# A change to a kernel

A Trainium2 kernel in raw Bass. Each change is traced through the code before it is run; then its result is given, and at the end why.

## The inputs

The reference program's inputs, by name, type and shape:

~~~text
x: float32 [4, 256, 256]
itok_BxS_13_99985: int32 [4, 256]
ctx_2048: float32 [4, 256, 256]
L0_ffn_Wg: float32 [8, 256]
L0_ffn_W1: float32 [8, 176, 256]
L0_ffn_W2: float32 [8, 176, 256]
L0_ffn_W3: float32 [8, 256, 176]
~~~

## The kernel

This version passes the check below.

~~~python
from contextlib import ExitStack
import concourse.bass as bass
from concourse import mybir
from concourse.alu_op_type import AluOpType as ALU
F32 = mybir.dt.float32
F32R = mybir.dt.float32r
I32 = mybir.dt.int32
U32 = mybir.dt.uint32
ACT = mybir.ActivationFunctionType
P = 128
TOKENS, D = 1024, 256
TILES = TOKENS // P
HALF_TILES = TILES // 2
HALF = HALF_TILES * P
KD = D // P
VOCAB, EXPERTS1, FF1 = 12500, 4, 256
EXPERTS2, FF2 = 8, 176
CHUNKS = (EXPERTS1 * FF1 // P, EXPERTS2 * FF2 // P)
ROWS = (P // EXPERTS1, P // EXPERTS2)
UP_COLS = (KD * P, 2 * KD * P)
PIECE = tuple(n + D for n in UP_COLS)
EPS = 1e-5
PER_EXPERT = VOCAB // EXPERTS1
LAG = 3
BUFFERS = 3
DVE_TILES = 2
RING = 5
WARM = 24
STEPS = [(b, h, c) for b in range(2) for h in range(2) for c in range(CHUNKS[b])]
FIRST = {(b, h): STEPS.index((b, h, 0)) for b in range(2) for h in range(2)}
LAST = {(b, h): FIRST[b, h] + CHUNKS[b] - 1 for b in range(2) for h in range(2)}
NSTEPS = len(STEPS)
WAYS = ((0, 1), (1, 0), (1, 1))
WAY_START = {(0, 1): 0, (1, 0): LAST[0, 0] + 1, (1, 1): LAST[0, 1] + 1}
STAGES = {
    "sum": (None, 1, 2),
    "statistics": (None, 2, 3),
    "inverse_deviation": (1, 3, 4),
    "normalise": (4, 3, 4),
    "transpose_tokens": ((7, 0), (6, 0), (6, 1)),
    "tokens_hi": (7, 5, 6),
    "tokens_lo": (6, 4, 6),
    "scores": (None, (7, 0), (7, 0)),
    "score_rows": (None, 7, 7),
    "transpose_scores": (None, (8, 0), (8, 0)),
    "best_two": (None, 7, 8),
    "tanh": (None, 7, 8),
    "softmax": (None, 7, 8),
    "transpose_gates": ((3, 0), (9, 0), (10, 1)),
    "gates_out": (2, 8, 9),
}
FIRST_PIECES = 4
SPLIT_AT = {1: ((0, 4), (0, 5)), 2: ((0, 6),), 3: ((0, 7),)}
SPLIT_AT |= {q: ((1, c),) for c, q in enumerate((6, 8, 10, 14))}
SPLIT_AT |= {FIRST[1, 0] + c - 4: ((1, c),) for c in range(4, CHUNKS[1])}
VECTOR_LO = ((0, 0), (0, 5), (0, 6), (0, 7))
LATE_LO = (1, 3)
ROUTER_STEP = 10
def due(stage, q, slot=None):
    found = []
    for way, at in zip(WAYS, STAGES[stage]):
        if at is not None and at == ((q - WAY_START[way]) if slot is None else (q - WAY_START[way], slot)):
            found.append(way)
    return found
C_IDENT, C_IOTA = 0, P
CONSTS = P + EXPERTS2
def ffn_moe(nc, x, token_ids, weights1, weights2, router, consts, out):
    x_v = x.rearrange("(p t) d -> p t d", t=TILES)
    out_v = out.rearrange("(p t) d -> p t d", t=TILES)
    ctx = ExitStack()
    with ctx:
        def sb(name, shape, dt=F32):
            return ctx.enter_context(nc.sbuf_tensor(name, shape, dt))
        def sem(name):
            return ctx.enter_context(nc.semaphore(name))
        x_sb = sb("x_sb", [P, TILES, D])
        x2_sb = sb("x2_sb", [P, TILES, D])
        norm = sb("norm", [P, HALF_TILES, D])
        out_sb = x_sb
        ids_sb = sb("ids_sb", [P, TILES], I32)
        consts_sb = sb("consts_sb", [P, CONSTS])
        router_raw = sb("router_raw", [P, KD, EXPERTS2])
        router_hl = sb("router_hl", [P, KD, 2, EXPERTS2], F32R)
        raw = sb("raw", [P, RING, PIECE[1]])
        warm_sb = sb("warm_sb", [P, HALF], mybir.dt.bfloat16)
        w_hi = (sb("w_hi1", [P, CHUNKS[0], PIECE[0]], F32R), sb("w_hi2", [P, CHUNKS[1], PIECE[1]], F32R))
        w_lo = (sb("w_lo1", [P, CHUNKS[0], PIECE[0]], F32R), sb("w_lo2", [P, CHUNKS[1], PIECE[1]], F32R))
        hT_hi = sb("hT_hi", [P, 2, KD, HALF], F32R)
        hT_lo = sb("hT_lo", [P, 2, KD, HALF], F32R)
        gate = sb("gate", [P, 2, HALF])
        gate_rows = sb("gate_rows", [P, TILES, P])
        silu = sb("silu", [P, BUFFERS, HALF])
        gated = sb("gated", [P, BUFFERS, HALF])
        act = sb("act", [P, BUFFERS, HALF])
        act_hi = sb("act_hi", [P, BUFFERS, HALF], F32R)
        act_lo = sb("act_lo", [P, BUFFERS, HALF], F32R)
        reached = sb("reached", [P, EXPERTS1 + 1, TILES])
        one_hot = sb("one_hot", [P, EXPERTS1, TILES])
        stats = sb("stats", [P, TILES, 6])
        mv = sb("mv", [P, TILES, 2])
        var = sb("var", [P, TILES])
        rstd = sb("rstd", [P, TILES])
        shift = sb("shift", [P, TILES])
        minus_mean = sb("minus_mean", [P, TILES])
        minus_half = sb("minus_half", [P, TILES])
        score_part = sb("score_part", [P, HALF_TILES, EXPERTS2])
        score = sb("score", [P, HALF_TILES, EXPERTS2])
        top = sb("top", [P, HALF_TILES, 8])
        top_i = sb("top_i", [P, HALF_TILES, 8], U32)
        score_rows = sb("score_rows", [2 * EXPERTS2, HALF])
        gap = sb("gap", [P, HALF_TILES])
        th = sb("th", [P, HALF_TILES])
        prob = sb("prob", [P, 2, HALF_TILES])
        pick = sb("pick", [P, 2, HALF_TILES, EXPERTS2])
        w_tok = sb("w_tok", [P, HALF_TILES, EXPERTS2])
        z = [ctx.enter_context(nc.psum_tensor(f"z{i}", [P, HALF], F32)) for i in range(4)]
        y = [[ctx.enter_context(nc.psum_tensor(f"y{h}{i}", [P, 2 * D], F32)) for i in range(2)] for h in range(2)]
        x_in = [sem(f"x_in{i}") for i in range(TILES // 2)]
        ids_in, consts_in, router_in = sem("ids_in"), sem("consts_in"), sem("router_in")
        w_in = [[sem(f"w_in{b}_{c}") for c in range(CHUNKS[b])] for b in range(2)]
        w_hi_done, w_lo_pool, w_lo_vector = sem("w_hi_done"), sem("w_lo_pool"), sem("w_lo_vector")
        router_hi_done, router_lo_done = sem("router_hi_done"), sem("router_lo_done")
        reached_done, one_hot_done, gate_rows_done = sem("reached_done"), sem("one_hot_done"), sem("gate_rows_done")
        gate_T, gate_done = sem("gate_T"), sem("gate_done")
        var_done, rstd_done = sem("var_done"), sem("rstd_done")
        norm_done, norm_T = sem("norm_done"), sem("norm_T")
        shift_done, norm_act = sem("shift_done"), sem("norm_act")
        hT_hi_done, hT_lo_done = sem("hT_hi_done"), sem("hT_lo_done")
        scored, score_rows_done, scores_T = sem("scored"), sem("score_rows_done"), sem("scores_T")
        gap_done, th_done = sem("gap_done"), sem("th_done")
        up_done, silu_done, gated_done, act_done = sem("up_done"), sem("silu_done"), sem("gated_done"), sem("act_done")
        act_hi_done, act_lo_done = sem("act_hi_done"), sem("act_lo_done")
        down_done, last_tiles, tile_ready = sem("down_done"), sem("last_tiles"), sem("tile_ready")
        warm_in, x2_done, out_ready, stored = sem("warm_in"), sem("x2_done"), sem("out_ready"), sem("stored")
        vector_chain = sem("vector_chain")
        block = ctx.enter_context(nc.Block())
        ident = consts_sb[:, C_IDENT:C_IDENT + P]
        iota = consts_sb[:, C_IOTA:C_IOTA + EXPERTS2]
        def piece_no(b, c):
            return b * CHUNKS[0] + c + 1
        def wait_lo(engine, b, c):
            vector = [p for p in VECTOR_LO if p <= (b, c)]
            if (b, c) in VECTOR_LO:
                engine.wait_ge(w_lo_vector, len(vector))
            else:
                engine.wait_ge(w_lo_pool, piece_no(b, c) - len(vector))
        def raw_piece(b, c):
            return raw[:, (piece_no(b, c) - 1) % RING, 0:PIECE[b]]
        def ln_no(b, h):
            return 2 * b + h
        LN_PARTS = ((0, range(0, 2)), (0, range(2, 4)), (1, range(4, 8)), (2, range(0, 4)), (3, range(4, 8)))
        def ln_part_no(n, t):
            return [i for i, (m, tiles) in enumerate(LN_PARTS) if m == n and t in tiles][0] + 1
        def gate_bank(b, h):
            return y[1][h] if b == 0 else y[h][0]
        def z_banks(q):
            return [z[q % 4]] if STEPS[q][0] == 0 else z[2 * (q % 2):2 * (q % 2) + 2]
        def tiles_of(h):
            return range(h * HALF_TILES, (h + 1) * HALF_TILES)
        @block.sync
        def _(sp):
            def load_piece(b, c):
                if piece_no(b, c) > RING:
                    n = piece_no(b, c) - RING - 1
                    wait_lo(sp, *((0, n) if n < CHUNKS[0] else (1, n - CHUNKS[0])))
                sp.dma_start(raw_piece(b, c), (weights1, weights2)[b][:, c, :]).then_inc(w_in[b][c], 16)
            def load_x(i):
                sp.dma_start(x_sb[:, 2 * i:2 * i + 2, :], x_v[:, 2 * i:2 * i + 2, :]).then_inc(x_in[i], 16)
            load_x(0)
            load_x(1)
            sp.dma_start(consts_sb[:], consts).then_inc(consts_in, 16)
            for c in range(3):
                load_piece(0, c)
            load_x(2)
            load_x(3)
            for c in range(3, CHUNKS[0]):
                load_piece(0, c)
            sp.dma_start(router_raw[:], router).then_inc(router_in, 16)
            for c in range(CHUNKS[1]):
                load_piece(1, c)
            for pair in range(TILES // 4):
                sp.wait_ge(out_ready, pair + 1)
                tiles = slice(2 * pair, 2 * pair + 2)
                sp.dma_start(out_v[:, tiles, :], out_sb[:, tiles, :]).then_inc(stored, 16)
            for i in (0, 2):
                t = HALF_TILES + i
                sp.wait_ge(tile_ready, i + 1)
                sp.dma_start(out_v[:, t, :], out_sb[:, t, :]).then_inc(stored, 16)
            sp.wait_ge(stored, 16 * (TILES // 4 + HALF_TILES))
        @block.gpsimd
        def _(pool):
            def weight_lo(b, c):
                pool.wait_ge(w_hi_done, piece_no(b, c))
                nc.gpsimd.tensor_tensor(w_lo[b][:, c, :], raw_piece(b, c), w_hi[b][:, c, :].bitcast(F32),
                                        ALU.subtract).then_inc(w_lo_pool, 1)
            def inverse_deviation(b, h):
                for part, (n, tiles) in enumerate(LN_PARTS):
                    if n == ln_no(b, h):
                        pool.wait_ge(var_done, part + 1)
                        cols = slice(tiles.start, tiles.stop)
                        nc.gpsimd.tensor_tensor(rstd[:, cols], var[:, cols], minus_half[:, cols], ALU.pow)\
                            .then_inc(rstd_done, 1)
            def scaled_mean(b, h):
                pool.wait_ge(rstd_done, ln_part_no(ln_no(b, h), h * HALF_TILES))
                cols = slice(h * HALF_TILES + DVE_TILES, (h + 1) * HALF_TILES)
                nc.gpsimd.tensor_tensor(shift[:, cols], minus_mean[:, cols], rstd[:, cols], ALU.mult).then_inc(shift_done, 1)
            nc.gpsimd.memset(minus_half[:], -0.5).then_inc(reached_done, 1)
            nc.gpsimd.memset(reached[:, 0, :], 1.0).then_inc(reached_done, 1)
            nc.gpsimd.memset(reached[:, EXPERTS1, :], 0.0).then_inc(reached_done, 1)
            pool.wait_ge(ids_in, 16)
            for e in range(1, EXPERTS1):
                nc.gpsimd.tensor_scalar(reached[:, e, :], ids_sb[:], float(e * PER_EXPERT), None, ALU.is_ge)\
                    .then_inc(reached_done, 1)
            pool.wait_ge(reached_done, EXPERTS1 + 2)
            nc.gpsimd.tensor_tensor(one_hot[:], reached[:, 0:EXPERTS1, :], reached[:, 1:, :], ALU.subtract)\
                .then_inc(one_hot_done, 1)
            inverse_deviation(0, 0)
            pool.wait_ge(w_lo_vector, 1)
            for c in range(FIRST_PIECES):
                if (0, c) not in VECTOR_LO:
                    weight_lo(0, c)
            for q, (b, h, c) in enumerate(STEPS):
                if b == 0:
                    pool.wait_ge(silu_done, q + 1)
                    if q >= BUFFERS:
                        pool.wait_ge(act_done, q - BUFFERS + 1)
                    if c == 0:
                        pool.wait_ge(gate_done, ln_no(b, h) + 1)
                    nc.gpsimd.tensor_tensor(gated[:, q % BUFFERS, :], silu[:, q % BUFFERS, :], gate[:, h, :], ALU.mult)\
                        .then_inc(gated_done, 1)
                for bb, hh in due("inverse_deviation", q):
                    inverse_deviation(bb, hh)
                    scaled_mean(bb, hh)
                if LATE_LO in SPLIT_AT.get(q - 1, ()):
                    weight_lo(*LATE_LO)
                for piece in SPLIT_AT.get(q, ()):
                    if piece not in VECTOR_LO and piece != LATE_LO:
                        weight_lo(*piece)
        @block.scalar
        def _(act_e):
            def weight_hi(b, c):
                act_e.wait_ge(w_in[b][c], 16)
                nc.scalar.copy(w_hi[b][:, c, :], raw_piece(b, c)).then_inc(w_hi_done, 1)
            def tokens_hi(b, h):
                for k in range(KD):
                    act_e.wait_ge(norm_T, KD * ln_no(b, h) + k + 1)
                    if b == 1 and k == 0:
                        act_e.wait_ge(up_done, LAST[0, h] + 1)
                    nc.scalar.copy(hT_hi[:, h, k, :], y[h][k][:]).then_inc(hT_hi_done, 1)
            def normalise_rest(b, h, src):
                act_e.wait_ge(shift_done, ln_no(b, h))
                act_e.wait_ge(rstd_done, ln_part_no(ln_no(b, h), h * HALF_TILES))
                act_e.wait_ge(norm_T, KD * ln_no(b, h))
                for i in range(DVE_TILES, HALF_TILES):
                    t = h * HALF_TILES + i
                    nc.scalar.activation(norm[:, i, :], src[:, t, :], ACT.Identity, bias=shift[:, t:t + 1],
                                         scale=rstd[:, t:t + 1]).then_inc(norm_act, 1)
            def gates_out(b, h):
                act_e.wait_ge(gate_T, ln_no(b, h) + 1)
                if b == 1:
                    act_e.wait_ge(gated_done, LAST[0, h] + 1)
                nc.scalar.copy(gate[:, h, :], gate_bank(b, h)[:]).then_inc(gate_done, 1)
            def round_act(q):
                act_e.wait_ge(act_done, q + 1)
                if q >= BUFFERS:
                    act_e.wait_ge(down_done, q - BUFFERS + 1)
                nc.scalar.copy(act_hi[:, q % BUFFERS, :], act[:, q % BUFFERS, :]).then_inc(act_hi_done, 1)
            def spread_gates(h):
                t0 = h * HALF_TILES
                rows = gate_rows[:, t0:t0 + HALF_TILES, :].rearrange("p t (e r) -> p t e r", r=ROWS[0])
                picks = one_hot[:, :, t0:t0 + HALF_TILES].rearrange("p e t -> p t e").unsqueeze(3)
                nc.scalar.copy(rows, picks.to_broadcast([P, HALF_TILES, EXPERTS1, ROWS[0]]))\
                    .then_inc(gate_rows_done, 1)
            act_e.dma_start(ids_sb[:], token_ids).then_inc(ids_in, 16)
            nc.scalar.preload_act_table(ACT.Silu)
            weight_hi(0, 0)
            act_e.wait_ge(one_hot_done, 1)
            spread_gates(0)
            weight_hi(0, 1)
            weight_hi(0, 2)
            tokens_hi(0, 0)
            weight_hi(0, 3)
            gates_out(0, 0)
            spread_gates(1)
            for q, (b, h, c) in enumerate(STEPS):
                act_e.wait_ge(up_done, q + 1)
                if q >= BUFFERS:
                    act_e.wait_ge(act_done, q - BUFFERS + 1)
                nc.scalar.activation(silu[:, q % BUFFERS, :], z_banks(q)[0][:], ACT.Silu).then_inc(silu_done, 1)
                first_tokens = [way for way in due("tokens_hi", q) if way != (1, 1)]
                for way in first_tokens:
                    tokens_hi(*way)
                if q >= 1:
                    round_act(q - 1)
                if q == ROUTER_STEP:
                    act_e.wait_ge(router_in, 16)
                    nc.scalar.copy(router_hl[:, :, 0, :], router_raw[:]).then_inc(router_hi_done, 1)
                if not first_tokens:
                    for way in due("tokens_hi", q):
                        tokens_hi(*way)
                for _, hh in due("score_rows", q):
                    act_e.wait_ge(scored, hh + 1)
                    nc.scalar.copy(score_rows[:], y[hh][0][0:2 * EXPERTS2, :]).then_inc(score_rows_done, 1)
                for _, hh in due("tanh", q):
                    act_e.wait_ge(gap_done, hh + 1)
                    nc.scalar.activation(th[:], gap[:], ACT.Tanh, scale=0.5).then_inc(th_done, 1)
                for way in due("gates_out", q):
                    gates_out(*way)
                for piece in SPLIT_AT.get(q, ()):
                    weight_hi(*piece)
                for bb, hh in due("normalise", q):
                    normalise_rest(bb, hh, (x_sb, x2_sb)[bb])
            round_act(NSTEPS - 1)
            for i in (1, 3):
                t = HALF_TILES + i
                act_e.wait_ge(tile_ready, i + 1)
                act_e.dma_start(out_v[:, t, :], out_sb[:, t, :]).then_inc(stored, 16)
        @block.vector
        def _(dve):
            chain = [0]
            def link(ins):
                chain[0] += 1
                ins.then_inc(vector_chain, 1)
                dve.wait_ge(vector_chain, chain[0])
            def statistics(b, h, src):
                for n, tiles in LN_PARTS:
                    if n == ln_no(b, h):
                        for t in tiles:
                            if b == 0 and t % 2 == 0:
                                dve.wait_ge(x_in[t // 2], 16)
                            last = nc.vector.bn_stats(stats[:, t, :], src[:, t, :])
                        link(last)
                        for t in tiles:
                            last = nc.vector.bn_aggr(mv[:, t, :], stats[:, t, :])
                        link(last)
                        cols = slice(tiles.start, tiles.stop)
                        if ln_no(b, h):
                            nc.vector.tensor_scalar(minus_mean[:, cols], mv[:, cols, 0], -1.0, None, ALU.mult)
                        nc.vector.tensor_scalar(var[:, cols], mv[:, cols, 1], EPS, None, ALU.add).then_inc(var_done, 1)
            def normalise(b, h, src):
                if ln_no(b, h):
                    dve.wait_ge(norm_T, KD * ln_no(b, h))
                for i, t in list(enumerate(tiles_of(h)))[:DVE_TILES if ln_no(b, h) else HALF_TILES]:
                    dve.wait_ge(rstd_done, ln_part_no(ln_no(b, h), t))
                    nc.vector.tensor_scalar(norm[:, i, :], src[:, t, :], mv[:, t, 0:1], rstd[:, t:t + 1],
                                            ALU.subtract, ALU.mult).then_inc(norm_done, 1)
            def tokens_lo(b, h):
                for k in range(KD):
                    dve.wait_ge(hT_hi_done, KD * ln_no(b, h) + k + 1)
                    nc.vector.tensor_tensor(hT_lo[:, h, k, :], y[h][k][:], hT_hi[:, h, k, :].bitcast(F32),
                                            ALU.subtract).then_inc(hT_lo_done, 1)
            def add_bank(h, i, src, dst, done):
                t = h * HALF_TILES + 2 * i
                nc.vector.tensor_tensor(dst[:, t:t + 2, :].rearrange("p t d -> p (t d)"), y[h][i][:],
                                        src[:, t:t + 2, :].rearrange("p t d -> p (t d)"), ALU.add).then_inc(done, 1)
            def add_block(b, h, src, dst, done):
                dve.wait_ge(down_done, LAST[b, h] + 1)
                for i in range(2):
                    add_bank(h, i, src, dst, done)
            def best_two(h):
                dve.wait_ge(scores_T, h + 1)
                sc = y[h][1][:, 0:HALF_TILES * 2 * EXPERTS2].rearrange("p (t a e) -> p t a e", a=2, e=EXPERTS2)
                link(nc.vector.tensor_copy(score_part[:], sc[:, :, 1, :]))
                link(nc.vector.tensor_tensor(score[:], sc[:, :, 0, :], score_part[:], ALU.add))
                for i in range(HALF_TILES):
                    last = nc.vector.max(top[:, i, :], score[:, i, :])
                link(last)
                for i in range(HALF_TILES):
                    last = nc.vector.max_index(top_i[:, i, :], top[:, i, :], score[:, i, :])
                link(last)
                nc.vector.tensor_tensor(gap[:], top[:, :, 1], top[:, :, 0], ALU.subtract).then_inc(gap_done, 1)
                for j in range(2):
                    last = nc.vector.tensor_tensor(
                        pick[:, j, :, :], iota.unsqueeze(1).to_broadcast([P, HALF_TILES, EXPERTS2]),
                        top_i[:, :, j:j + 1].to_broadcast([P, HALF_TILES, EXPERTS2]), ALU.is_equal)
                link(last)
            def softmax_gates(h):
                dve.wait_ge(th_done, h + 1)
                for j, s in enumerate((-0.5, 0.5)):
                    last = nc.vector.tensor_scalar(prob[:, j, :], th[:], s, 0.5, ALU.mult, ALU.add)
                link(last)
                for j in range(2):
                    last = nc.vector.tensor_tensor(
                        pick[:, j, :, :], pick[:, j, :, :],
                        prob[:, j, :].unsqueeze(2).to_broadcast([P, HALF_TILES, EXPERTS2]), ALU.mult)
                link(last)
                link(nc.vector.tensor_tensor(w_tok[:], pick[:, 0, :, :], pick[:, 1, :, :], ALU.add))
                for i, t in enumerate(tiles_of(h)):
                    nc.vector.tensor_copy(gate_rows[:, t, :].rearrange("p (e r) -> p e r", r=ROWS[1]),
                                          w_tok[:, i, :].unsqueeze(2).to_broadcast([P, EXPERTS2, ROWS[1]]))\
                        .then_inc(gate_rows_done, 1)
            def act_low(q):
                dve.wait_ge(act_hi_done, q + 1)
                if q >= BUFFERS:
                    dve.wait_ge(down_done, q - BUFFERS + 1)
                i = q % BUFFERS
                nc.vector.tensor_tensor(act_lo[:, i, :], act[:, i, :], act_hi[:, i, :].bitcast(F32), ALU.subtract)\
                    .then_inc(act_lo_done, 1)
            def weight_lo(b, c):
                dve.wait_ge(w_hi_done, piece_no(b, c))
                nc.vector.tensor_tensor(w_lo[b][:, c, :], raw_piece(b, c), w_hi[b][:, c, :].bitcast(F32),
                                        ALU.subtract).then_inc(w_lo_vector, 1)
            nc.vector.memset(warm_sb[:], 0.0).then_inc(warm_in, 1)
            statistics(0, 0, x_sb)
            normalise(0, 0, x_sb)
            for c in range(FIRST_PIECES):
                if (0, c) in VECTOR_LO:
                    weight_lo(0, c)
            tokens_lo(0, 0)
            statistics(0, 1, x_sb)
            for q, (b, h, c) in enumerate(STEPS):
                i = q % BUFFERS
                if b == 1:
                    dve.wait_ge(up_done, q + 1)
                    if c == 0:
                        dve.wait_ge(gate_done, ln_no(b, h) + 1)
                    nc.vector.tensor_tensor(gated[:, i, :], gate[:, h, :], z_banks(q)[1][:], ALU.mult)\
                        .then_inc(gated_done, 1)
                if q >= 1:
                    act_low(q - 1)
                dve.wait_ge(gated_done, q + 1)
                if b == 1:
                    dve.wait_ge(silu_done, q + 1)
                factor = z_banks(q)[0][:] if b == 0 else silu[:, i, :]
                nc.vector.tensor_tensor(act[:, i, :], gated[:, i, :], factor, ALU.mult).then_inc(act_done, 1)
                for piece in SPLIT_AT.get(q, ()):
                    if piece in VECTOR_LO:
                        weight_lo(*piece)
                if q == ROUTER_STEP:
                    dve.wait_ge(router_hi_done, 1)
                    nc.vector.tensor_tensor(router_hl[:, :, 1, :], router_raw[:], router_hl[:, :, 0, :].bitcast(F32),
                                            ALU.subtract).then_inc(router_lo_done, 1)
                for _, hh in due("sum", q):
                    add_block(0, hh, x_sb, x2_sb, x2_done)
                for _, hh in due("statistics", q):
                    dve.wait_ge(x2_done, 2 * hh + 2)
                    statistics(1, hh, x2_sb)
                for bb, hh in due("normalise", q):
                    normalise(bb, hh, (x_sb, x2_sb)[bb])
                for way in due("tokens_lo", q):
                    tokens_lo(*way)
                for _, hh in due("best_two", q):
                    best_two(hh)
                for _, hh in due("softmax", q):
                    softmax_gates(hh)
                if q == LAST[1, 0] + LAG + 1:
                    add_block(1, 0, x2_sb, out_sb, out_ready)
            act_low(NSTEPS - 1)
            for i in range(HALF_TILES):
                t = HALF_TILES + i
                dve.wait_ge(last_tiles, 2 * (i // 2) + 2)
                nc.vector.tensor_tensor(out_sb[:, t, :], y[1][i // 2][:, (i % 2) * D:(i % 2 + 1) * D], x2_sb[:, t, :],
                                        ALU.add).then_inc(tile_ready, 1)
        @block.tensor
        def _(pe):
            def transpose_gates(b, h, bank):
                for i, t in enumerate(tiles_of(h)):
                    pe.wait_ge(gate_rows_done, h + 1 if b == 0 else 2 + t + 1)
                    last = nc.tensor.transpose(bank[:, i * P:(i + 1) * P], gate_rows[:, t, :], ident)
                last.then_inc(gate_T, 1)
            def transpose_tokens(b, h):
                for k in range(KD):
                    for i in range(HALF_TILES):
                        n = ln_no(b, h)
                        if n == 0:
                            pe.wait_ge(norm_done, i + 1)
                        elif i < DVE_TILES:
                            pe.wait_ge(norm_done, HALF_TILES + DVE_TILES * (n - 1) + i + 1)
                        else:
                            pe.wait_ge(norm_act, (HALF_TILES - DVE_TILES) * (n - 1) + i - DVE_TILES + 1)
                        last = nc.tensor.transpose(y[h][k][:, i * P:(i + 1) * P], norm[:, i, k * P:(k + 1) * P], ident)
                    last.then_inc(norm_T, 1)
            def route_scores(h):
                pe.wait_ge(hT_hi_done, KD * ln_no(1, h) + KD)
                pe.wait_ge(router_lo_done, 1)
                pe.wait_ge(hT_lo_done, KD * ln_no(1, h) + 1)
                for k in range(KD):
                    nc.tensor.matmul(y[h][0][0:2 * EXPERTS2, :], router_hl[:, k, :, :].rearrange("p a e -> p (a e)"),
                                     hT_hi[:, h, k, :], start=(k == 0), stop=False, skip_group_check=True)
                pe.wait_ge(hT_lo_done, KD * ln_no(1, h) + KD)
                for k in range(KD):
                    last = nc.tensor.matmul(y[h][0][0:EXPERTS2, :], router_hl[:, k, 0, :], hT_lo[:, h, k, :],
                                            start=False, stop=(k == KD - 1), skip_group_check=True)
                last.then_inc(scored, 1)
            def transpose_scores(h):
                pe.wait_ge(score_rows_done, h + 1)
                for i in range(HALF_TILES):
                    last = nc.tensor.transpose(y[h][1][:, i * 2 * EXPERTS2:(i + 1) * 2 * EXPERTS2],
                                               score_rows[:, i * P:(i + 1) * P], ident[0:2 * EXPERTS2, 0:2 * EXPERTS2])
                last.then_inc(scores_T, 1)
            def up(q):
                b, h, c = STEPS[q]
                wait_lo(pe, b, c)
                if q >= len(z) and b == 0:
                    pe.wait_ge(act_done, q - len(z) + 1)
                elif b == 1 and q < FIRST[1, 0] + 2:
                    pe.wait_ge(act_done, 2 * q - FIRST[1, 0] - 2)
                elif b == 1:
                    pe.wait_ge(silu_done, q - 1)
                    pe.wait_ge(gated_done, q - 1)
                for m, bank in enumerate(z_banks(q)):
                    def product(w, tokens, k, **flags):
                        cols = slice((m * KD + k) * P, (m * KD + k + 1) * P)
                        return nc.tensor.matmul(bank[:], w[b][:, c, cols], tokens[:, h, k, :], **flags)
                    for k in range(KD):
                        if c == 0 and m == 0:
                            pe.wait_ge(hT_hi_done, KD * ln_no(b, h) + k + 1)
                        product(w_hi, hT_hi, k, start=(k == 0), stop=False)
                        product(w_lo, hT_hi, k, start=False, stop=False)
                    for k in range(KD):
                        if c == 0 and m == 0:
                            pe.wait_ge(hT_lo_done, KD * ln_no(b, h) + k + 1)
                        last = product(w_hi, hT_lo, k, start=False, stop=(k == KD - 1))
                last.then_inc(up_done, 1)
            def down(q):
                b, h, c = STEPS[q]
                pe.wait_ge(act_lo_done, q + 1)
                wd = slice(UP_COLS[b], PIECE[b])
                for i in range(HALF_TILES):
                    rows = slice(i * P, (i + 1) * P)
                    o = y[h][i // 2][:, (i % 2) * D:(i % 2 + 1) * D]
                    first = c == 0 and i % 2 == 0
                    for j, (a, w) in enumerate(((act_lo, w_hi), (act_hi, w_lo), (act_hi, w_hi))):
                        last = nc.tensor.matmul(o, a[:, q % BUFFERS, rows], w[b][:, c, wd], start=(first and j == 0),
                                                stop=(c == CHUNKS[b] - 1 and j == 2), skip_group_check=True)
                    if q == NSTEPS - 1:
                        last.then_inc(last_tiles, 1)
                if q < NSTEPS - 1:
                    last.then_inc(down_done, 1)
            def warm():
                for _ in range(WARM):
                    nc.tensor.matmul(z[3][:], warm_sb[:, 0:P], warm_sb[:], start=True, stop=True)
            def stages(q, slot):
                for way in due("transpose_gates", q, slot):
                    transpose_gates(*way, gate_bank(*way))
                for bb, hh in due("transpose_tokens", q, slot):
                    if bb == 0:
                        pe.wait_ge(gate_done, 2)
                    else:
                        pe.wait_ge(x2_done, 2 * hh + 2)
                    transpose_tokens(bb, hh)
                for _, hh in due("scores", q, slot):
                    route_scores(hh)
                for _, hh in due("transpose_scores", q, slot):
                    transpose_scores(hh)
            pe.wait_ge(warm_in, 1)
            warm()
            pe.wait_ge(consts_in, 16)
            transpose_gates(0, 0, gate_bank(0, 0))
            transpose_tokens(0, 0)
            for q in range(NSTEPS + LAG):
                if q < NSTEPS:
                    up(q)
                stages(q, 0)
                if q >= LAG:
                    b, h, c = STEPS[q - LAG]
                    if c == 0:
                        if b == 0:
                            pe.wait_ge(hT_lo_done, KD * ln_no(0, h) + KD)
                        else:
                            pe.wait_ge(gate_done, ln_no(1, h) + 1)
                    down(q - LAG)
                stages(q, 1)
def kernel(x, itok_BxS_13_99985, ctx_2048, L0_ffn_Wg, L0_ffn_W1, L0_ffn_W2, L0_ffn_W3):
    import numpy as np
    import concourse.bacc as bacc
    from concourse.bass_utils import run_bass_kernel_spmd
    c1, c2 = CHUNKS
    ctx = np.asarray(ctx_2048)
    up1 = ctx.reshape(EXPERTS1, c1, ROWS[0], KD, P).transpose(4, 1, 3, 0, 2).reshape(P, c1, KD * P)
    down1 = ctx.reshape(EXPERTS1, D, c1, ROWS[0]).transpose(0, 3, 2, 1).reshape(P, c1, D)
    ups2 = [np.asarray(w).reshape(EXPERTS2, c2, ROWS[1], KD, P).transpose(4, 1, 3, 0, 2).reshape(P, c2, KD * P)
            for w in (L0_ffn_W1, L0_ffn_W2)]
    down2 = np.asarray(L0_ffn_W3).reshape(EXPERTS2, D, c2, ROWS[1]).transpose(0, 3, 2, 1).reshape(P, c2, D)
    consts = np.zeros((P, CONSTS), np.float32)
    consts[:, C_IDENT:C_IDENT + P] = np.eye(P)
    consts[:, C_IOTA:] = np.arange(EXPERTS2)
    arrays = {
        "x_dram": np.ascontiguousarray(np.asarray(x).reshape(TOKENS, D)),
        "token_ids_dram": np.ascontiguousarray(np.asarray(itok_BxS_13_99985).reshape(P, TILES)),
        "weights1_dram": np.ascontiguousarray(np.concatenate([up1, down1], axis=2)),
        "weights2_dram": np.ascontiguousarray(np.concatenate([*ups2, down2], axis=2)),
        "router_dram": np.ascontiguousarray(np.asarray(L0_ffn_Wg).reshape(EXPERTS2, KD, P).transpose(2, 1, 0)),
        "consts_dram": consts,
    }
    nc = bacc.Bacc("TRN2", target_bir_lowering=False, num_devices=1)
    ins = [nc.dram_tensor(n, a.shape, mybir.dt.from_np(a.dtype), kind="ExternalInput").ap() for n, a in arrays.items()]
    out = nc.dram_tensor("out_dram", (TOKENS, D), F32, kind="ExternalOutput").ap()
    ffn_moe(nc, *ins, out)
    r = run_bass_kernel_spmd(nc, [arrays], core_ids=[0])
    return r.results[0]["out_dram"].reshape(np.asarray(x).shape)
~~~

## The check

Each version is built for the chip and then run in the instruction-level simulator with its race detector on. The run must end, and the outputs must be finite and agree with the reference within bounds. A version can fail by a data race, a semaphore race, a deadlock, NaN or inf, wrong values, a read of memory that it has not written, or a refusal by the build. The simulator fills memory that was never written with NaN and refuses most reads of bytes that still belong to an earlier tile. The race detector takes semaphore waits and drains, with what follows from them, as order. Queue order serves between TensorE's matmuls and transposes, except in the row-tile case below; on another engine it does not order a compute instruction's write after an earlier compute instruction's read, whatever the distance. It also counts as data races, when nothing orders them, two engines on one PSUM bank and 32-partition quadrant, reads included; two matmuls from different row tiles of one tiling mode into one bank and quadrant; and two Pool instructions in which different Q7 cores both read or both write the same 16 partitions, the cores being counted from each operand's start partition. A wait on an engine's compute instruction covers its earlier compute instructions. Most reads of SBUF or PSUM bytes last written under another tensor's name are refused, padding included.

## Change 1, to the kernel above

~~~diff
--- before.py
+++ after.py
@@ -35,12 +35,12 @@
 STAGES = {
     "sum": (None, 1, 2),
     "statistics": (None, 2, 3),
-    "inverse_deviation": (1, 3, 4),
+    "inverse_deviation": (2, 3, 4),
     "normalise": (4, 3, 4),
     "transpose_tokens": ((7, 0), (6, 0), (6, 1)),
     "tokens_hi": (7, 5, 6),
     "tokens_lo": (6, 4, 6),
-    "scores": (None, (7, 0), (7, 0)),
+    "scores": (None, (7, 0), (7, 1)),
     "score_rows": (None, 7, 7),
     "transpose_scores": (None, (8, 0), (8, 0)),
     "best_two": (None, 7, 8),
@@ -155,6 +155,8 @@
             return y[1][h] if b == 0 else y[h][0]
         def z_banks(q):
             return [z[q % 4]] if STEPS[q][0] == 0 else z[2 * (q % 2):2 * (q % 2) + 2]
+        def act_place(q):
+            return z_banks(q)[0][:] if STEPS[q][0] == 0 else act[:, q % BUFFERS, :]
         def tiles_of(h):
             return range(h * HALF_TILES, (h + 1) * HALF_TILES)
         @block.sync
@@ -264,7 +266,7 @@
                 act_e.wait_ge(act_done, q + 1)
                 if q >= BUFFERS:
                     act_e.wait_ge(down_done, q - BUFFERS + 1)
-                nc.scalar.copy(act_hi[:, q % BUFFERS, :], act[:, q % BUFFERS, :]).then_inc(act_hi_done, 1)
+                nc.scalar.copy(act_hi[:, q % BUFFERS, :], act_place(q)).then_inc(act_hi_done, 1)
             def spread_gates(h):
                 t0 = h * HALF_TILES
                 rows = gate_rows[:, t0:t0 + HALF_TILES, :].rearrange("p t (e r) -> p t e r", r=ROWS[0])
@@ -394,7 +396,7 @@
                 if q >= BUFFERS:
                     dve.wait_ge(down_done, q - BUFFERS + 1)
                 i = q % BUFFERS
-                nc.vector.tensor_tensor(act_lo[:, i, :], act[:, i, :], act_hi[:, i, :].bitcast(F32), ALU.subtract)\
+                nc.vector.tensor_tensor(act_lo[:, i, :], act_place(q), act_hi[:, i, :].bitcast(F32), ALU.subtract)\
                     .then_inc(act_lo_done, 1)
             def weight_lo(b, c):
                 dve.wait_ge(w_hi_done, piece_no(b, c))
@@ -414,15 +416,15 @@
                     dve.wait_ge(up_done, q + 1)
                     if c == 0:
                         dve.wait_ge(gate_done, ln_no(b, h) + 1)
-                    nc.vector.tensor_tensor(gated[:, i, :], gate[:, h, :], z_banks(q)[1][:], ALU.mult)\
+                    nc.vector.tensor_tensor(z_banks(q)[1][:], gate[:, h, :], z_banks(q)[1][:], ALU.mult)\
                         .then_inc(gated_done, 1)
                 if q >= 1:
                     act_low(q - 1)
                 dve.wait_ge(gated_done, q + 1)
                 if b == 1:
                     dve.wait_ge(silu_done, q + 1)
-                factor = z_banks(q)[0][:] if b == 0 else silu[:, i, :]
-                nc.vector.tensor_tensor(act[:, i, :], gated[:, i, :], factor, ALU.mult).then_inc(act_done, 1)
+                factors = (gated[:, i, :], z_banks(q)[0][:]) if b == 0 else (z_banks(q)[1][:], silu[:, i, :])
+                nc.vector.tensor_tensor(act_place(q), *factors, ALU.mult).then_inc(act_done, 1)
                 for piece in SPLIT_AT.get(q, ()):
                     if piece in VECTOR_LO:
                         weight_lo(*piece)
@@ -492,12 +494,11 @@
                 b, h, c = STEPS[q]
                 wait_lo(pe, b, c)
                 if q >= len(z) and b == 0:
-                    pe.wait_ge(act_done, q - len(z) + 1)
+                    pe.wait_ge(act_lo_done, q - len(z) + 1)
                 elif b == 1 and q < FIRST[1, 0] + 2:
-                    pe.wait_ge(act_done, 2 * q - FIRST[1, 0] - 2)
+                    pe.wait_ge(act_lo_done, 2 * q - FIRST[1, 0] - 2)
                 elif b == 1:
-                    pe.wait_ge(silu_done, q - 1)
-                    pe.wait_ge(gated_done, q - 1)
+                    pe.wait_ge(act_done, q - 1)
                 for m, bank in enumerate(z_banks(q)):
                     def product(w, tokens, k, **flags):
                         cols = slice((m * KD + k) * P, (m * KD + k + 1) * P)
~~~

### Trace

1. Hunks in order.
 - STAGES: "inverse_deviation" for way (0,1) moves from q=1 to q=2 (Pool; rstd, shift, `rstd_done`, `shift_done`). "scores" for way (1,1) moves from slot 0 to slot 1 of its step (PE; y[1][0], `scored`).
 - `act_place(q)` is new: z_banks(q)[0] for b=0, the SBUF tensor act for b=1.
 - `round_act` (ScalarE) and `act_low` (VectorE) read act_place(q).
 - VectorE's b=1 gated product is written in place into z_banks(q)[1]; the act product takes its factors from there and writes act_place(q).
 - `up` waits: `act_lo_done` replaces `act_done` for b=0 and for steps 16 and 17; from step 18 on, `act_done >= q-1` replaces the silu/gated pair.

2. Numbers. CHUNKS=(8,11). Steps 0-7 are (0,0), 8-15 are (0,1), 16-26 are (1,0), 27-37 are (1,1); NSTEPS=38, FIRST[1,0]=16. WAY_START is 0, 8 and 16 for ways (0,1), (1,0) and (1,1).

3. Does the later inverse_deviation starve anyone? Pool at q=2 waits `var_done >= 3`, which `statistics(0, 1, x_sb)` meets before VectorE's loop. The users are normalise at q=4 on VectorE and ScalarE, and Pool's step 2 needs only `silu_done >= 3`. This closes.

4. Scores for (1,1) now come at PE iteration 23, after down(20). ScalarE's step 23 waits `scored >= 2`. down(20) needs `act_lo_done >= 21`, which VectorE gives in step 21. transpose_scores is at iteration 24 slot 0, behind up(24), whose `act_done >= 23` comes from VectorE's step 22. down(20) has h=0 and writes y[0], while the scores write y[1][0]. No cycle and no shared bank here.

5. Operand legality. For b=0 the act product reads gated (SBUF) and z (PSUM), and act_low reads z and act_hi (SBUF). For b=1 the gated product reads gate (SBUF) and z, and the act product reads z and silu (SBUF). Each has one PSUM tensor input, as the Trainium skill's PSUM page requires for VectorE, and the PSUM writes are fp32. ScalarE may read PSUM. Legal.

6. Bank order for b=0, bank z[q%4]. up(q) increments `up_done`; ScalarE reads for Silu; Pool's gated(q) waits `silu_done`; VectorE's in-place write waits `gated_done >= q+1`, so it follows the Silu read. round_act(q) waits `act_done >= q+1`. act_low(q) waits `act_hi_done >= q+1`, which also orders VectorE's read after its own write. up(q+4) waits `act_lo_done >= q+1`, behind both readers. Does anything share the bank unordered? Each z is [128, 512] fp32, one 2 KiB bank, so no.

7. Do the later `act_lo_done` waits still get met in the b=0 steps? act_low(q-4) sits in VectorE's step q-3.
 - up(4): `act_lo_done >= 1`, act_low(0), VectorE step 1, after round_act(0) in ScalarE's step 1. Met.
 - VectorE's step 6 stops in tokens_lo(0,1) until ScalarE's step 7, which needs transpose_tokens at PE iteration 7 slot 0, behind up(7). up(7) needs act_low(3), VectorE step 4. Met.
 - VectorE's step 9 stops in add_block for down(7), PE iteration 10. up(10) needs act_low(6), step 7; down(7) needs act_low(7), step 8. Met.
 - VectorE's step 12 stops in tokens_lo(1,0), needing PE iteration 14 slot 0. up(14) needs `act_lo_done >= 11`, act_low(10), step 11. Met.
 - VectorE's step 15 stops in best_two(0) for PE iteration 16 slot 0 (transpose_scores). up(16) needs 2*16-16-2 = 14, act_low(13), step 14. Met.

8. up(17): `pe.wait_ge(act_lo_done, 2 * q - FIRST[1, 0] - 2)` gives 34-16-2 = 16. The sixteenth increment is act_low(15), since each act_low increments once, in order. Where does VectorE issue it? In step 16, by `if q >= 1: act_low(q - 1)`, and that line stands after the b=1 block.

9. What stands before it in step 16? `dve.wait_ge(up_done, q + 1)` needs up(16), which is met. Then, with c=0, `dve.wait_ge(gate_done, ln_no(b, h) + 1)` asks `gate_done >= 3`. Only gates_out increments `gate_done`, once per call: (0,0), then (0,1), then (1,0). The third is gates_out(1,0), at ScalarE's step 8+8 = 16, and it begins `act_e.wait_ge(gate_T, ln_no(b, h) + 1)`, so `gate_T >= 3`.

10. Who makes the third gate_T? transpose_gates(1,0) on PE, with STAGES entry (9, 0): q = 8+9 = 17, slot 0. In PE's loop `up(q)` precedes `stages(q, 0)`, so it stands behind up(17) in PE's own stream. Could another call supply it earlier? The (0,1) entry is at q=3 and gives 2; the pre-loop call gives 1; (1,1) is at q=26 slot 1. None can.

11. The cycle: up(17) waits for act_low(15); act_low(15) stands behind VectorE's `gate_done >= 3`; that waits for ScalarE's gates_out(1,0); that waits for `gate_T >= 3`; that stands behind up(17). A queue does not step over a blocked wait. With the old wait, `act_done >= 16` meant act(15), issued in VectorE's step 15, so the cycle was absent.

12. up(18) onward waits `act_done >= q-1`, i.e. act(q-2), the last reader of the second bank of that pair, behind `silu_done`, which covers the Silu read of the first. That is sufficient. For b=1, VectorE's write then read of z_banks(q)[1] is covered by its own `gated_done >= q+1` wait.

13. Weighing. The b=0 in-place accesses are ordered, operands are legal, and no earlier race or unwritten read was found up to step 16. The circular wait at up(17) follows from stream positions alone, so it arises on every schedule. The forecast is a stop there: PE at up(17), VectorE in step 16 and ScalarE in step 16 wait on each other.

Verdict before the run: it deadlocks (chance of passing: 2 in 100).

### Result

The version deadlocked.

~~~text
DeadlockException: Deadlock detected!
simulate(): machine quiescent with 50 timeline(s) still parked — deadlock:
  core 0 I-1416: parked on SemWait { wait: SyncWait { sync_type: semaphore, id: 154, ant_name: Some("act_lo_done"), wait_mode: sem_ge_imm, wait_value: Some(16), wait_reg: None }, receive_overhead_ns: 29 }
  core 0 I-1438: parked on Dev
~~~

## Trying a fix

Step 11 found it: the parked wait `act_lo_done` for 16 is up(17)'s, and the message is cut after it. Only act_low(15) supplies that count, so with PE's order left as it is, act_low(15) must precede VectorE's `gate_done >= 3`. Moving act_low keeps the new PSUM reuse wait, which protects z[3].

~~~diff
--- before.py
+++ after.py
@@ -413,4 +413,6 @@
             for q, (b, h, c) in enumerate(STEPS):
                 i = q % BUFFERS
+                if q >= 1:
+                    act_low(q - 1)
                 if b == 1:
                     dve.wait_ge(up_done, q + 1)
@@ -419,6 +421,4 @@
                     nc.vector.tensor_tensor(z_banks(q)[1][:], gate[:, h, :], z_banks(q)[1][:], ALU.mult)\
                         .then_inc(gated_done, 1)
-                if q >= 1:
-                    act_low(q - 1)
                 dve.wait_ge(gated_done, q + 1)
                 if b == 1:
~~~

act_low(15) now needs only round_act(15), which ScalarE issues in step 16 before gates_out(1,0), and `down_done >= 13` from PE iteration 15. Thus up(17) proceeds and the third gate_T follows. Counts and b=0 order stay. For b=1, round_act(q-1) needs up(q) but not gated(q), so no new cycle appears; the wait on gated(q) now also covers act_low(q-1). A fault beyond step 16 that the stop hid is the remaining risk, judged small. Chance of passing: 91 in 100.

The patched version passed the check.

The pass confirms that act_low(15) ahead of the gate wait breaks the cycle and that no second fault appears in the simulator; the patched version was not run on a chip. The patch cures the fault but adds more order than needed: only step 16 required the move, yet in steps 17 to 37 gated(q) also waits for round_act(q-1), giving up that overlap. All of change 1 stays; its hunks were not tested alone.

## Why change 1 failed

An in-order queue cannot reach an increment behind a wait whose own supply is queued behind that increment's consumer. The rule comes from the order of the printed lines on VectorE and PE. In the passing kernel the wait was on `act_done`, met by the product of step 15, before the gate wait. A chip would hang as well (not run): the waits are in the program, and the Trainium skill's page on debugging hangs names unsatisfiable semaphore waits as a cause.

The trace in hindsight. The forecast of the trace was right. Steps 8 to 11 decided it and hold. The stop at up(17) shows that the earlier waits up to up(16), examined in step 7, were passed. The failing run reached none of the orderings that step 12 covers, since VectorE stopped before gated(16) and PE before up(18); the patched version's pass supports them in the simulator, with act_low(q-1) ahead of gated(q).

To carry over. When a wait is moved to a later signal, find where the producer's queue issues that signal, and check that no wait ahead of it depends on work queued behind the moved wait, especially at the step where one block hands over to the next.
